# A change to a kernel

A Trainium2 kernel in raw Bass. Each change is traced through the code before it is run; then its result is given, and at the end why.

## The kernel

This version passes the check below. Parts that the changes do not touch are left out, as marked.

~~~python
import math
from contextlib import ExitStack
import concourse.bass as bass
from concourse import mybir
P = 128
F32 = mybir.dt.float32
F32R = mybir.dt.float32r
BF16 = mybir.dt.bfloat16
I32 = mybir.dt.int32
U32 = mybir.dt.uint32
ALU = mybir.AluOpType
ACT = mybir.ActivationFunctionType
# ... lines 13 to 16 left out
H = 256
HEADS = 4
DH = H // HEADS
R = 64
LOT = 10
GROUP = 4
BLOCK_TILES = 8
BLOCK = P * BLOCK_TILES
class Turns:
    def __init__(self, eng, name):
        self.eng = eng
        self.now, self.next, self.now16, self.next16 = (
            eng.alloc_register(f"{name}_{x}") for x in ("now", "next", "now16", "next16"))
        self.before, self.after, self.before16 = (eng.alloc_register(f"{name}_{x}") for x in ("before", "after", "before16"))
        for reg, start in ((self.before, 0), (self.now, 1), (self.next, 2), (self.after, 3), (self.before16, 0), (self.now16, 16), (self.next16, 32)):
            eng.reg_mov(reg, start)
        self.tiles, self.tiles_before = (eng.alloc_register(f"{name}_{x}") for x in ("tiles", "tiles_before"))
        self.reached = eng.alloc_register(f"{name}_reached")
        eng.reg_mov(self.tiles, LOT)
        eng.reg_mov(self.tiles_before, 0)
    def tile(self, j):
        return self.eng.snap(self.tiles, min_val=LOT) + (j + 1)
    def tile_before(self, j):
        return self.eng.snap(self.tiles_before, min_val=0) + (j + 1)
    def reach(self, j):
        self.eng.reg_add(self.reached, self.tiles, j + 1)
        return self.reached
    def reach_before(self, j):
        self.eng.reg_add(self.reached, self.tiles_before, j + 1)
        return self.reached
    def step(self):
        self.eng.reg_add(self.tiles, self.tiles, LOT)
        self.eng.reg_add(self.tiles_before, self.tiles_before, LOT)
        for reg, by in ((self.before, 1), (self.now, 1), (self.next, 1), (self.after, 1), (self.before16, 16), (self.now16, 16), (self.next16, 16)):
            self.eng.reg_add(reg, reg, by)
def gnn_kernel(nc, x, src_tiles, dst_tiles, edge_weight_tiles, src_first, dst_first, edge_attr_t,
               weight, attn_l, attn_r, ln_g, ln_b, wqkv_t, bqkv, wo_t, bo, wd_t, bd, out):
    N = x.shape[0]
    E = edge_attr_t.shape[1]
    BLOCKS = -(-E // BLOCK)
    TILES = -(-N // (P * LOT)) * LOT
    NP = TILES * P
    assert NP >= N + P, "a window that starts at the last node stays in the tables"
    LOTS = TILES // LOT
    FULL, REST = N // P, N % P
    TAB = H + 2 * HEADS
# ... lines 63 to 69 stand in the diff
        def keep(name, shape, dt):
            return top.enter_context(nc.sbuf_tensor(name, shape, dt))
        x_sb = keep("x_sb", [P, TILES, H], F32)
        ident = keep("ident", [P, P], F32)
        ident_bf = keep("ident_bf", [P, P], BF16)
        iota = keep("iota", [P, P], F32)
        steps = keep("steps", [P, 64], F32)
        wqkv = keep("wqkv", [P, 2, 3 * H], F32)
        bias_qkv = keep("bias_qkv", [P, 3 * H], F32)
        wo = keep("wo", [P, 2, H], F32)
        bo_rep = keep("bo_rep", [P, H], F32)
        src_idx = keep("src_idx", [P, BLOCKS * BLOCK_TILES], I32)
# ... lines 82 to 88 left out
        with nc.cleanup_on_exit(), ExitStack() as ctx:
            def sb(name, shape, dt):
                return ctx.enter_context(nc.sbuf_tensor(name, shape, dt))
            def psum(name, shape, dt):
                return ctx.enter_context(nc.psum_tensor(name, shape, dt))
            def sem(name):
                return nc.alloc_semaphore(name=name)
# ... lines 96 to 132 left out
            go = sem("go")
            angle_ready, sine_ready, bd_zero = sem("angle_ready"), sem("sine_ready"), sem("bd_zero")
            landed, stored = ([sem(f"{n}{j}") for j in range(LOT)] for n in ("landed", "stored"))
            turned, turned_copied, projected, projected_copied, out_free = (
                sem(n) for n in ("turned", "turned_copied", "projected", "projected_copied", "out_free"))
            with nc.Block() as block:
                @block.sync
                def _(sp):
# ... lines 141 to 149 left out
                    with sp.Fori(0, LOTS) as lot:
                        for j in range(LOT):
                            reached = turn.reach(j)
# ... lines 153 to 165 left out
                def _(pool):
# ... lines 167 to 181 left out
                    def load(row, j, rows):
                        reached = turn.reach_before(j)
# ... lines 184 to 237 left out
                def _(pe):
# ... lines 239 to 242 left out
                    def turn_tile(j, lands):
# ... lines 244 to 246 left out
                        for k in range(2):
                            last = nc.tensor.transpose(turned_ps[:, j % 2, k * P:(k + 1) * P], x_in[:, j, k * P:(k + 1) * P], ident[:])
                        last.then_inc(turned, 1)
                    def lot_products(lands):
                        turn_tile(0, lands[0])
                        for j in range(LOT):
# ... lines 253 to 256 left out
                            for k in range(2):
                                last = nc.tensor.matmul(xt_ps[:, j % 2, 0:TAB], x_t[:, j % 2, k * P:(k + 1) * P], w_ext[:, k, :], start=(k == 0), stop=(k == 1))
# ... lines 259 to 266 left out
                    for part, (a, b) in enumerate(((0, 512), (512, 768))):
                        for k in range(2):
                            last = nc.tensor.matmul(bias_ps[part][:, 0:b - a], b_wide[:, k, :], wqkv[:, k, a:b], start=(k == 0), stop=(k == 1))
                        last.then_inc(bias_done, 1)
                @block.vector
                def _(dve):
# ... lines 273 to 281 left out
                    for a in range(2):
                        for k in range(2):
                            last = nc.vector.tensor_tensor(w_attn[:, a, k, :], w_ext[:, k, 0:H], attn[:, a, :], ALU.mult)
                    then(last)
                    for a in range(2):
                        for k in range(2):
                            last = nc.vector.tensor_reduce(w_ext[:, k, H + a * HEADS:H + (a + 1) * HEADS],
# ... lines 289 to 350 left out
class Scope:
    def __init__(self, nc, ctx, prefix):
        self.nc, self.ctx, self.prefix = nc, ctx, prefix
    def sb(self, name, shape, dt):
        return self.ctx.enter_context(self.nc.sbuf_tensor(self.prefix + name, shape, dt))
    def psum(self, name, shape, dt):
        return self.ctx.enter_context(self.nc.psum_tensor(self.prefix + name, shape, dt))
    def sem(self, name):
        return self.nc.alloc_semaphore(name=self.prefix + name)
    def sems(self, name, n):
        return [self.sem(f"{name}{j}") for j in range(n)]
def layer0(nc, a):
    x_sb, ident, wqkv, bias_qkv, first_idx = (a[n] for n in ("x_sb", "ident", "wqkv", "bias_qkv", "first_idx"))
    xt_tab, q_tab, kv_tab, TILES, LOTS, TAB = (a[n] for n in ("xt_tab", "q_tab", "kv_tab", "TILES", "LOTS", "TAB"))
    with nc.cleanup_on_exit(), ExitStack() as ctx:
        scope = Scope(nc, ctx, "l0_")
        sb, psum, sem, sems = scope.sb, scope.psum, scope.sem, scope.sems
        idx = sb("idx", [P, 2, LOT], I32)
# ... lines 369 to 379 left out
        inverse = sb("inverse", [P, LOT], F32)
        rstd = sb("rstd", [P, LOT], F32)
        shift = sb("shift", [P, LOT], F32)
# ... lines 383 to 389 stand in the diff
        kv_ps = psum("kv_ps", [P, 2, 2 * H], F32)
        src_landed, dst_landed = sems("src_landed", LOT), sems("dst_landed", LOT)
        idx_ready, scored, leaked, topped, centred, exped, totalled, inverted, alpha_ready = (
            sem(n) for n in ("idx_ready", "scored", "leaked", "topped", "centred", "exped", "totalled", "inverted", "alpha_ready"))
        weighed_ready, mixed_ready, sum_ready, stat_ready, x1_ready, stat2_ready, normed_ready = (
            sem(n) for n in ("weighed", "mixed", "sum", "stat", "x1", "stat2", "normed_ready"))
# ... lines 396 to 403 stand in the diff
            @block.gpsimd
            def _(pool):
                turn = Turns(pool, "pool_l0")
                pool.sem_inc(go, 1)
                for s in [idx_ready]:
                    pool.sem_inc(s, 1)
                with pool.Fori(0, LOTS) as lot:
                    pool.wait_ge(scored, turn.now)
                    pool.wait_ge(weighed_ready, turn.tile_before(LOT - 1))
                    nc.gpsimd.tensor_copy(idx[:], first_idx[:, :, bass.ds(lot * LOT, LOT)]).then_inc(idx_ready, 1)
                    pool.wait_ge(go, 1)
                    pool.wait_ge(idx_ready, turn.next)
                    for j in range(LOT):
                        pool.indirect_dma_start(by_src[:, j, :], None, xt_tab,
                                                bass.IndirectOffsetOnAxis(ap=idx[:, 0, j:j + 1], axis=0)).then_inc(src_landed[j], 16)
                        reached = turn.reach_before(j)
                        pool.wait_ge(go, 1)
                        pool.wait_ge(weighed_ready, reached)
                        pool.indirect_dma_start(by_dst[:, j, :], None, xt_tab,
                                                bass.IndirectOffsetOnAxis(ap=idx[:, 1, j:j + 1], axis=0)).then_inc(dst_landed[j], 16)
                    turn.step()
            @block.sync
            def _(sp):
                turn = Turns(sp, "sp_l0")
                sp.sem_inc(out_free, 2 * LOT)
                def release(j):
                    sp.wait_ge(stored[j], turn.now16)
                    sp.wait_ge(stored2[j], turn.now16)
                    sp.sem_inc(out_free, 1)
                with sp.Fori(0, LOTS) as lot:
# ... lines 434 to 441 stand in the diff
                        sp.dma_start(kv_tab[bass.ds(lot * (LOT * P) + j * P, P), :], kv_out[:, j, :]).then_inc(stored2[j], 16)
                        if j >= 4:
                            release(j - 4)
# ... lines 445 to 448 left out
            def _(pe):
                turn = Turns(pe, "pe_l0")
                pe.sem_inc(turned, LOT)
                pe.sem_inc(q_done, LOT)
                pe.sem_inc(kv_done, 2 * LOT)
                with pe.Fori(0, LOTS) as lot:
                    def turn_tile(j):
                        pe.wait_ge(normed_ready, turn.tile(j))
                        wait_slot(pe, turned_copied, j, turn)
                        for k in range(2):
                            last = nc.tensor.transpose(turned_ps[:, j % 2, k * P:(k + 1) * P], normed[:, j, k * P:(k + 1) * P], ident[:])
                        last.then_inc(turned, 1)
                    turn_tile(0)
                    for j in range(LOT):
                        if j + 1 < LOT:
                            turn_tile(j + 1)
                        pe.wait_ge(turned_copied, turn.tile(j))
                        wait_slot(pe, q_copied, j, turn)
                        for k in range(2):
                            last = nc.tensor.matmul(q_ps[:, j % 2, 0:H], normed_t[:, j % 2, k * P:(k + 1) * P], wqkv[:, k, 0:H],
                                                    start=(k == 0), stop=(k == 1))
                        last.then_inc(q_done, 1)
                        wait_slot(pe, kv_copied, j, turn)
                        for k in range(2):
                            last = nc.tensor.matmul(kv_ps[:, j % 2, :], normed_t[:, j % 2, k * P:(k + 1) * P], wqkv[:, k, H:3 * H],
                                                    start=(k == 0), stop=(k == 1))
                        last.then_inc(kv_done, 1)
                    turn.step()
            @block.scalar
            def _(act):
# ... lines 479 to 485 stand in the diff
                    if j >= 2:
                        act.wait_ge(kv_done, turn.tile(j - 2))
# ... lines 488 to 493 stand in the diff
                    nc.scalar.activation(prob[:], score[:], ACT.Exp).then_inc(exped, 1)
                def root(inverses, scales):
                    act.wait_ge(inverses, turn.next)
                    nc.scalar.activation(rstd[:], inverse[:], ACT.Sqrt).then_inc(scales, 1)
                def first_norm(lot):
                    root(inverse_ready, rstd_ready)
                    act.wait_ge(shift_ready, turn.next)
                    for j in range(LOT):
                        nc.scalar.activation(x_sb[:, bass.ds(lot * LOT + j, 1), :].rearrange("p a c -> p (a c)"), summed[:, j, :], ACT.Identity,
                                             bias=shift[:, j:j + 1], scale=rstd[:, j:j + 1]).then_inc(x1_ready, 1)
                def second_norm(lot):
                    root(inverse2_ready, rstd2_ready)
                    act.wait_ge(shift2_ready, turn.next)
                    for j in range(LOT):
                        reached = turn.reach_before(j)
                        act.wait_ge(go, 1)
                        act.wait_ge(turned, reached)
                        nc.scalar.activation(normed[:, j, :],
                                             x_sb[:, bass.ds(lot * LOT + j, 1), :].rearrange("p a c -> p (a c)"), ACT.Identity,
                                             bias=shift[:, j:j + 1], scale=rstd[:, j:j + 1]).then_inc(normed_ready, 1)
                probabilities()
                first_norm(0)
                second_norm(0)
# ... lines 517 to 545 stand in the diff
                        dve.wait_ge(dst_landed[j], turn.now16)
                    nc.vector.tensor_tensor(score[:], by_src[:, :, H:H + HEADS], by_dst[:, :, H + HEADS:], ALU.add).then_inc(scored, 1)
                    dve.wait_ge(scored, turn.next)
                    nc.vector.scalar_tensor_tensor(out=leaky[:], in0=score[:], scalar=SLOPE, in1=score[:], op0=ALU.mult, op1=ALU.max).then_inc(leaked, 1)
# ... lines 550 to 552 left out
                    nc.vector.tensor_tensor(score[:], leaky[:], top_score[:].unsqueeze(2).broadcast_to([P, LOT, HEADS]), ALU.subtract).then_inc(centred, 1)
                    dve.wait_ge(exped, turn.next)
                    nc.vector.tensor_reduce(total[:], prob[:], AX.X, ALU.add).then_inc(totalled, 1)
# ... lines 556 to 558 left out
                    nc.vector.tensor_tensor(leaky[:], prob[:], top_score[:].unsqueeze(2).broadcast_to([P, LOT, HEADS]), ALU.mult).then_inc(alpha_ready, 1)
                    dve.wait_ge(alpha_ready, turn.next)
                def scale_and_shift(aggregated, added_eps, inverses, scales, shifts):
                    dve.wait_ge(aggregated, turn.next)
                    nc.vector.tensor_scalar(shift[:], mean_var[:, :, 1], EPS, None, ALU.add).then_inc(added_eps, 1)
# ... lines 564 to 566 left out
                    nc.vector.scalar_tensor_tensor(out=shift[:], in0=mean_var[:, :, 0], scalar=-1.0, in1=rstd[:], op0=ALU.mult, op1=ALU.mult).then_inc(shifts, 1)
                def mix(lot, lagged):
                    for i in range(LOT + 4):
                        if i < LOT:
                            nc.vector.tensor_tensor(weighed[:, i % 3, :].rearrange("p (h d) -> p h d", h=HEADS),
                                                    by_dst[:, i, 0:H].rearrange("p (h d) -> p h d", h=HEADS),
                                                    leaky[:, i, :].unsqueeze(2).broadcast_to([P, HEADS, DH]), ALU.mult).then_inc(weighed_ready, 1)
                        if 0 <= i - 1 < LOT:
                            j = i - 1
                            dve.wait_ge(weighed_ready, turn.tile(j))
                            nc.vector.tensor_reduce(mixed[:, j % 3, :], weighed[:, j % 3, :].rearrange("p (h d) -> p d h", h=HEADS), AX.X, ALU.add).then_inc(mixed_ready, 1)
                        if 0 <= i - 2 < LOT:
                            j = i - 2
                            dve.wait_ge(mixed_ready, turn.tile(j))
                            dve.wait_ge(x1_ready, turn.tile_before(j))
                            nc.vector.tensor_tensor(summed[:, j, :].rearrange("p (h d) -> p h d", h=HEADS),
                                                    x_sb[:, bass.ds(lot * LOT + j, 1), :].rearrange("p a (h d) -> p (a h) d", h=HEADS),
                                                    mixed[:, j % 3, :].unsqueeze(1).broadcast_to([P, HEADS, DH]), ALU.add).then_inc(sum_ready, 1)
                        if 0 <= i - 3 < LOT:
                            j = i - 3
                            dve.wait_ge(sum_ready, turn.tile(j))
                            nc.vector.bn_stats(stats[:, j, :], summed[:, j, :]).then_inc(stat_ready, 1)
                        if 0 <= i - 4 < LOT:
                            j = i - 4
                            reached = turn.reach(j)
                            dve.wait_ge(go, 1)
                            dve.wait_ge(stat_ready, reached)
# ... lines 594 to 599 stand in the diff
                    dve.wait_ge(normed_ready, turn.tile_before(LOT - 1))
                    mix(lot, lagged)
# ... lines 602 to 607 stand in the diff
                            dve.wait_ge(go, 1)
                            dve.wait_ge(x1_ready, reached)
                            nc.vector.bn_stats(stats[:, i, :], x_sb[:, bass.ds(lot * LOT + i, 1), :].rearrange("p a c -> p (a c)")).then_inc(stat2_ready, 1)
                        if i >= 1:
                            reached = turn.reach(i - 1)
                            dve.wait_ge(go, 1)
                            dve.wait_ge(stat2_ready, reached)
# ... lines 615 to 631 stand in the diff
    q_tab, kv_tab, sum_tab, edge_attr_t, NP, N, E, BLOCKS = (
        a[n] for n in ("q_tab", "kv_tab", "sum_tab", "edge_attr_t", "NP", "N", "E", "BLOCKS"))
    T, G = BLOCK_TILES, GROUP
    HALF = BLOCK // 2
    with nc.cleanup_on_exit(), ExitStack() as ctx:
        scope = Scope(nc, ctx, "e_")
        sb, psum, sem, sems = scope.sb, scope.psum, scope.sem, scope.sems
        attr = sb("attr", [P, 2, HALF], F32)
        high = sb("high", [P, 2, HALF], F32R)
        low = sb("low", [P, 2, HALF], F32R)
# ... lines 642 to 657 stand in the diff
        attn = sb("attn", [P, 2, G], F32)
        sums = sb("sums", [P, H], F32)
        gate_ps = [psum(f"gate_ps{s}", [P, 2 * H], F32) for s in range(2)]
        q_ps = psum("q_ps", [P, T, H], F32)
        hot_ps = psum("hot_ps", [P, G, P], BF16)
        sum_ps = psum("sum_ps", [P, H], F32)
        attr_top, attr_bottom = sems("attr_top", 2), sems("attr_bottom", 2)
        q_landed = sem("q_landed")
# ... lines 666 to 677 stand in the diff
        sums_2 = sem("sums_2")
        go = sem("go")
        zeroed, dummy_gathers, ready = sem("zeroed"), sem("dummy_gathers"), sem("ready")
        def visits(eng, t):
            return eng.value_load(walk[0:1, 0, bass.ds(t, 1)], min_val=1, max_val=-(-N // P))
        def window_row(eng, first, r):
            return nc.s_assert_within(first + r * P, 0, NP - P,
                                      skip_runtime_bounds_check_because="a window starts at or below the largest dst")
# ... lines 686 to 689 left out
        with nc.Block() as block:
            @block.sync
            def _(sp):
                turn = Turns(sp, "sp_e")
                def load_attr(g, first):
                    sp.wait_ge(go, 1)
                    sp.wait_ge(high_ready[g], turn.now)
                    sp.wait_ge(low_ready[g], turn.now)
                    part = edge_attr_t[:, bass.ds(first + g * HALF, HALF)]
# ... lines 699 to 701 left out
                with sp.Fori(0, BLOCKS) as t:
                    n = visits(sp, t)
                    node = sp.value_load(walk[0:1, 1, bass.ds(t, 1)], min_val=0, max_val=N - 1)
                    edge = sp.value_load(walk[0:1, 2, bass.ds(t, 1)], min_val=0, max_val=E - BLOCK)
# ... lines 706 to 714 stand in the diff
            @block.gpsimd
# ... lines 716 to 732 stand in the diff
                nc.gpsimd.memset(low[:].bitcast(F32), 0.0).then_inc(dummy_gathers, 1)
                pool.wait_ge(dummy_gathers, 2)
                nc.gpsimd.memset(low[64:65, :, :].bitcast(F32), 1.0).then_inc(dummy_gathers, 1)
# ... lines 736 to 765 stand in the diff
                for group in (gate_done, q_done, hot_turned):
                    for s in group:
                        pe.sem_inc(s, 1)
                for s in summed_2:
# ... lines 770 to 779 stand in the diff
                    for k in range(g * G, g * G + G):
                        last = nc.tensor.transpose(hot_ps[:, k % G, :], hot[:, k, :], ident_bf[:])
                    last.then_inc(hot_turned[g], 1)
                def gate(k):
                    g = k // G
                    if k % G == 0:
                        pe.wait_ge(high_ready[g], turn.next)
                        pe.wait_ge(low_ready[g], turn.next)
                    if k >= 2:
                        pe.wait_ge(gate_ready[k - 2], turn.next)
                    else:
                        pe.wait_ge(gate_ready[T - 2 + k], turn.now)
                    cols = slice((k % G) * P, (k % G + 1) * P)
                    nc.tensor.matmul(gate_ps[k % 2][:], high[:, g, cols], wd_hi_lo[:], start=True, stop=False)
# ... lines 794 to 808 stand in the diff
                    with pe.Fori(0, n):
                        for g in range(2):
                            for j in range(G):
# ... lines 812 to 817 left out
                        turn.step()
                for k in range(T):
                    segment_sum(k)
# ... lines 821 to 827 stand in the diff
                    act.wait_ge(attr_top[g], landed)
                    act.wait_ge(attr_bottom[g], landed)
                    act.wait_ge(gate_done[G * g + G - 1], used)
                    nc.scalar.copy(tiled(high[:, g, :]), columns(attr[:, g, :])).then_inc(high_ready[g], 1)
                def weigh(k):
                    act.wait_ge(attn_2[k // G], turn.next)
                    act.wait_ge(summed_2[k], turn.now)
# ... lines 835 to 848 stand in the diff
                    act.wait_ge(summed_2[T - 1], turn.next)
# ... lines 850 to 862 stand in the diff
                                weigh(2 * k + 1)
                            tile(k)
                            if k == 1:
                                round_attr(1, turn.now16, turn.now)
# ... lines 867 to 869 left out
                        for k in range(G, T):
                            if k < G + 2:
                                weigh(2 * k - G)
                                weigh(2 * k - G + 1)
                            tile(k)
                            if k == G + 1:
# ... lines 876 to 882 stand in the diff
                        turn.step()
                for k in range(G):
                    weigh(k)
                second_silu()
                for k in range(G, T):
                    weigh(k)
                take_sums()
# ... lines 890 to 930 stand in the diff
                    nc.vector.tensor_tensor(tiled(low[0:R, g, :]), columns(attr[0:R, g, :]), tiled(high[0:R, g, :]), ALU.subtract).then_inc(low_ready[g], 1)
                used_before = [turn.now]
                dve.wait_ge(zeroed, 1)
                low_attr(0, turn.next)
                with dve.Fori(0, BLOCKS) as t:
                    n = visits(dve, t)
                    with dve.Fori(0, n) as r:
                        nc.vector.tensor_scalar(place[:], dst_f[:, bass.ds(t * T, T)], window_f[:, bass.ds(t, 1)],
                                                steps[:, bass.ds(r, 1)], ALU.subtract, ALU.subtract).then_inc(place_ready, 1)
                        for j in range(G):
                            edges(G + j)
                            if j == 0:
                                attend(0)
# ... lines 944 to 952 stand in the diff
                        for j in range(G):
                            edges(j)
                            if j == 0:
                                attend(1)
                                dve.wait_ge(attn_2[0], turn.next)
                                dve.wait_ge(attn_2[1], turn.next)
                                nc.vector.tensor_copy(cut_now[:].rearrange("p g j -> p (g j)"), cut[:, bass.ds(t * T, T)])
# ... lines 960 to 970 left out
def output_stage(nc, a):
    x_sb, ident, wo, bo_rep, sum_tab, out, TILES, LOTS, N = (
        a[n] for n in ("x_sb", "ident", "wo", "bo_rep", "sum_tab", "out", "TILES", "LOTS", "N"))
    with nc.cleanup_on_exit(), ExitStack() as ctx:
        scope = Scope(nc, ctx, "o_")
        sb, psum, sem, sems = scope.sb, scope.psum, scope.sem, scope.sems
        sums = sb("sums", [P, LOT, H], F32)
# ... lines 978 to 988 left out
        landed, stored, go = sems("landed", LOT), sems("stored", LOT), sem("go")
        turned, turned_copied, done, biased, sum_ready, stat_ready, result_ready, result_free = (
            sem(n) for n in ("turned", "turned_copied", "done", "biased", "sum_ready", "stat_ready", "result_ready", "result_free"))
        var_ready, padded, inverse_ready, rstd_ready, shift_ready = (
            sem(n) for n in ("var_ready", "padded", "inverse_ready", "rstd_ready", "shift_ready"))
        with nc.Block() as block:
            @block.sync
            def _(sp):
                turn = Turns(sp, "sp_o")
                with sp.Fori(0, LOTS) as lot:
                    for j in range(LOT):
                        reached = turn.reach_before(j)
# ... lines 1001 to 1005 left out
            def _(pool):
# ... lines 1007 to 1009 left out
                def store(row, j, rows):
                    reached = turn.reach(j)
# ... lines 1012 to 1034 left out
            def _(pe):
# ... lines 1036 to 1038 left out
                def turn_tile(j):
                    pe.wait_ge(landed[j], turn.now16)
                    wait_slot(pe, turned_copied, j, turn)
                    for k in range(2):
                        last = nc.tensor.transpose(turned_ps[:, j % 2, k * P:(k + 1) * P], sums[:, j, k * P:(k + 1) * P], ident[:])
                    last.then_inc(turned, 1)
                with pe.Fori(0, LOTS):
                    turn_tile(0)
                    for j in range(LOT):
# ... lines 1048 to 1051 left out
                        for k in range(2):
                            last = nc.tensor.matmul(out_ps[:, j % 2, 0:H], sums_t[:, j % 2, k * P:(k + 1) * P], wo[:, k, :],
# ... lines 1054 to 1057 left out
            def _(act):
# ... lines 1059 to 1062 left out
                def copy_turned(j):
                    act.wait_ge(turned, turn.tile(j))
                    wait_slot(act, done, j, turn)
                    nc.scalar.copy(sums_t[:, j % 2, :], turned_ps[:, j % 2, 0:H]).then_inc(turned_copied, 1)
# ... lines 1067 to 1132 left out
    tiles = -(-n_nodes // (P * LOT)) * LOT
# ... lines 1134 to 1136 left out
        last = values[n_edges - BLOCK:].reshape(1, 2, P, GROUP)
# ... lines 1138 to 1162 left out
~~~

## The check

Each version is built for the chip and then run in the instruction-level simulator with its race detector on. The run must end, and the outputs must be finite and agree with the reference within bounds. A version can fail by a data race, a semaphore race, a deadlock, NaN or inf, wrong values, a read of memory that it has not written, or a refusal by the build. The simulator fills memory that was never written with NaN and refuses most reads of bytes that still belong to an earlier tile.

## Change 1, to the kernel above

~~~diff
--- before.py
+++ after.py
@@ -63,7 +63,7 @@
     MASKED = BLOCKS * BLOCK - E
     HALF = BLOCK // 2
     xt_tab = nc.dram_tensor("xt_tab", (NP, TAB), F32, kind="Internal").ap()
-    q_tab = nc.dram_tensor("q_tab", (NP, H), F32, kind="Internal").ap()
+    q_tab = nc.dram_tensor("q_tab", (NP, 2 * H), F32, kind="Internal").ap()
     kv_tab = nc.dram_tensor("kv_tab", (NP, 2 * H), F32, kind="Internal").ap()
     sum_tab = nc.dram_tensor("sum_tab", (NP, H), F32, kind="Internal").ap()
     with ExitStack() as top:
@@ -383,7 +383,8 @@
         summed = sb("summed", [P, LOT, H], F32)
         normed = sb("normed", [P, LOT, H], F32)
         normed_t = sb("normed_t", [P, 2, 2 * P], F32)
-        q_out = sb("q_out", [P, LOT, H], F32)
+        q_full = sb("q_full", [P, LOT, H], F32)
+        q_out = sb("q_out", [P, LOT, 2 * H], F32R)
         kv_out = sb("kv_out", [P, LOT, 2 * H], F32)
         turned_ps = psum("turned_ps", [P, 2, 512], F32)
         q_ps = psum("q_ps", [P, 2, 512], F32)
@@ -396,8 +397,8 @@
         var_ready, inverse_ready, rstd_ready, shift_ready, var2_ready, inverse2_ready, rstd2_ready, shift2_ready = (
             sem(n) for n in ("var_ready", "inverse_ready", "rstd_ready", "shift_ready", "var2_ready", "inverse2_ready", "rstd2_ready", "shift2_ready"))
         padded, padded2 = sem("padded"), sem("padded2")
-        turned, turned_copied, q_done, kv_done, q_copied, kv_copied, out_free = (
-            sem(n) for n in ("turned", "turned_copied", "q_done", "kv_done", "q_copied", "kv_copied", "out_free"))
+        turned, turned_copied, q_done, kv_done, q_copied, q_high, q_low, kv_copied, out_free = (
+            sem(n) for n in ("turned", "turned_copied", "q_done", "kv_done", "q_copied", "q_high", "q_low", "kv_copied", "out_free"))
         stored, stored2 = sems("stored", LOT), sems("stored2", LOT)
         go = sem("go")
         with nc.Block() as block:
@@ -434,8 +435,8 @@
                     for j in range(LOT):
                         reached = turn.reach(j)
                         sp.wait_ge(go, 1)
-                        sp.wait_ge(q_copied, reached)
-                        sp.dma_start(q_tab[bass.ds(lot * (LOT * P) + j * P, P), :], q_out[:, j, :]).then_inc(stored[j], 16)
+                        sp.wait_ge(q_low, reached)
+                        sp.dma_start(q_tab[bass.ds(lot * (LOT * P) + j * P, P), :], q_out[:, j, :].bitcast(F32)).then_inc(stored[j], 16)
                         reached = turn.reach(j)
                         sp.wait_ge(go, 1)
                         sp.wait_ge(kv_copied, reached)
@@ -479,7 +480,7 @@
                 turn = Turns(act, "act_l0")
                 for s in (exped, rstd_ready, rstd2_ready):
                     act.sem_inc(s, 1)
-                for s in (turned_copied, x1_ready, normed_ready):
+                for s in (turned_copied, x1_ready, normed_ready, q_high):
                     act.sem_inc(s, LOT)
                 def copy_turned(j):
                     act.wait_ge(turned, turn.tile_before(j))
@@ -488,6 +489,9 @@
                     else:
                         act.wait_ge(kv_done, turn.tile_before(LOT - 2 + j))
                     nc.scalar.copy(normed_t[:, j % 2, :], turned_ps[:, j % 2, 0:H]).then_inc(turned_copied, 1)
+                def round_q(j):
+                    act.wait_ge(q_copied, turn.tile_before(j))
+                    nc.scalar.copy(q_out[:, j, 0:H], q_full[:, j, :]).then_inc(q_high, 1)
                 def probabilities():
                     act.wait_ge(centred, turn.next)
                     act.wait_ge(alpha_ready, turn.now)
@@ -517,29 +521,41 @@
                 turn.step()
                 with act.Fori(1, LOTS) as lot:
                     probabilities()
-                    for j in range(6):
-                        copy_turned(j)
+                    for j in range(7):
+                        if j < 6:
+                            copy_turned(j)
+                        if j >= 1:
+                            round_q(j - 1)
                     first_norm(lot)
-                    for j in range(6, LOT):
-                        copy_turned(j)
+                    for j in range(6, LOT + 1):
+                        if j < LOT:
+                            copy_turned(j)
+                        if j >= 7:
+                            round_q(j - 1)
                     second_norm(lot)
                     turn.step()
-                for j in range(LOT):
-                    copy_turned(j)
+                for j in range(LOT + 1):
+                    if j < LOT:
+                        copy_turned(j)
+                    if j >= 1:
+                        round_q(j - 1)
             @block.vector
             def _(dve):
                 turn = Turns(dve, "dve_l0")
                 for s in (scored, leaked, topped, centred, totalled, inverted, alpha_ready, var_ready, padded, inverse_ready, shift_ready,
                           var2_ready, padded2, inverse2_ready, shift2_ready):
                     dve.sem_inc(s, 1)
-                for s in (weighed_ready, mixed_ready, sum_ready, stat_ready, stat2_ready, q_copied, kv_copied):
+                for s in (weighed_ready, mixed_ready, sum_ready, stat_ready, stat2_ready, q_copied, q_low, kv_copied):
                     dve.sem_inc(s, LOT)
                 def evacuate(j):
                     dve.wait_ge(q_done, turn.tile_before(j))
                     dve.wait_ge(out_free, turn.tile_before(j))
-                    nc.vector.tensor_tensor(q_out[:, j, :], q_ps[:, j % 2, 0:H], bias_qkv[:, 0:H], ALU.add).then_inc(q_copied, 1)
+                    nc.vector.tensor_tensor(q_full[:, j, :], q_ps[:, j % 2, 0:H], bias_qkv[:, 0:H], ALU.add).then_inc(q_copied, 1)
                     dve.wait_ge(kv_done, turn.tile(j))
                     nc.vector.tensor_tensor(kv_out[:, j, :], kv_ps[:, j % 2, :], bias_qkv[:, H:3 * H], ALU.add).then_inc(kv_copied, 1)
+                def low_q(j):
+                    dve.wait_ge(q_high, turn.tile_before(j))
+                    nc.vector.tensor_tensor(q_out[:, j, H:2 * H], q_full[:, j, :], q_out[:, j, 0:H], ALU.subtract).then_inc(q_low, 1)
                 def alphas():
                     for j in range(LOT):
                         dve.wait_ge(src_landed[j], turn.now16)
@@ -594,6 +610,8 @@
                             last = nc.vector.bn_aggr(mean_var[:, j, :], stats[:, j, :])
                         if lagged and i >= 2 and i % 2 == 0 and i // 2 - 1 < 6:
                             evacuate(i // 2 - 1)
+                            if i >= 6:
+                                low_q(i // 2 - 3)
                     last.then_inc(var_ready, 1)
                 def front(lot, lagged):
                     alphas()
@@ -602,6 +620,8 @@
                     scale_and_shift(var_ready, padded, inverse_ready, rstd_ready, shift_ready)
                     if lagged:
                         evacuate(6)
+                        low_q(4)
+                        low_q(5)
                     for i in range(LOT + 1):
                         if i < LOT:
                             reached = turn.reach(i)
@@ -615,17 +635,24 @@
                             last = nc.vector.bn_aggr(mean_var[:, i - 1, :], stats[:, i - 1, :])
                         if lagged and i == 5:
                             evacuate(7)
+                            low_q(6)
                     last.then_inc(var2_ready, 1)
                     scale_and_shift(var2_ready, padded2, inverse2_ready, rstd2_ready, shift2_ready)
                     if lagged:
                         evacuate(8)
+                        low_q(7)
                         evacuate(9)
+                        low_q(8)
+                        low_q(9)
                     turn.step()
                 front(0, False)
                 with dve.Fori(1, LOTS) as lot:
                     front(lot, True)
-                for j in range(LOT):
-                    evacuate(j)
+                for j in range(LOT + 1):
+                    if j < LOT:
+                        evacuate(j)
+                    if j >= 1:
+                        low_q(j - 1)
 def edge_stage(nc, a):
     ident_bf, iota, steps, src_idx, dst_f, cut, window_f, walk, wd_hi_lo, wd_bias = (
         a[n] for n in ("ident_bf", "iota", "steps", "src_idx", "dst_f", "cut", "window_f", "walk", "wd_hi_lo", "wd_bias"))
@@ -642,16 +669,13 @@
         idx = sb("idx", [P, T], I32)
         kv = sb("kv", [P, T, 2 * H], F32)
         gates = sb("gates", [P, T, 2 * H], F32)
-        q_win = sb("q_win", [P, H], F32)
-        q_high = sb("q_high", [P, H], F32R)
-        q_low = sb("q_low", [P, H], F32R)
+        q_win = sb("q_win", [P, 2 * H], F32R)
         place = sb("place", [P, T], F32)
         hot = sb("hot", [P, T, P], BF16)
         hot_t = sb("hot_t", [P, T, P], F32R)
         weighed_hot = sb("weighed_hot", [P, T, P], F32)
-        qk = sb("qk", [P, 2, H], F32)
+        gated = sb("gated", [P, T, 2 * H], F32)
         product = sb("product", [P, H], F32)
-        message = sb("message", [P, T, H], F32)
         dot = sb("dot", [P, 2, G], F32)
         silu_dot = sb("silu_dot", [P, 2, G], F32)
         cut_now = sb("cut_now", [P, 2, G], F32)
@@ -666,12 +690,10 @@
         kv_landed = sems("kv_landed", T)
         added = sem("added")
         high_ready, low_ready = sems("high_ready", 2), sems("low_ready", 2)
-        q_high_ready, q_low_ready, idx_ready, place_ready = (
-            sem(n) for n in ("q_high_ready", "q_low_ready", "idx_ready", "place_ready"))
+        idx_ready, place_ready = sems("idx_ready", 2), sem("place_ready")
         gate_done, gate_ready, q_done = (sems(n, T) for n in ("gate_done", "gate_ready", "q_done"))
         hot_ready, hot_turned, hot_t_ready = (sems(n, 2) for n in ("hot_ready", "hot_turned", "hot_t_ready"))
-        qk_ready, message_ready, kv_used = (sems(n, T) for n in ("qk_ready", "message_ready", "kv_used"))
-        dot_ready = sems("dot_ready", 2)
+        gated_ready, dotted = (sems(n, T) for n in ("gated_ready", "dotted"))
         silu_first, silu_second_2 = sem("silu_first"), sem("silu_second_2")
         attn_2 = sems("attn_2", 2)
         weighed_2, summed_2 = sems("weighed_2", T), sems("summed_2", T)
@@ -706,9 +728,8 @@
                     with sp.Fori(0, n) as r:
                         load_attr(0, edge)
                         sp.wait_ge(go, 1)
-                        sp.wait_ge(q_high_ready, turn.now)
-                        sp.wait_ge(q_low_ready, turn.now)
-                        sp.dma_start(q_win[:], q_tab[bass.ds(window_row(sp, node, r), P), :]).then_inc(q_landed, 16)
+                        sp.wait_ge(q_done[T - 1], turn.now)
+                        sp.dma_start(q_win[:].bitcast(F32), q_tab[bass.ds(window_row(sp, node, r), P), :]).then_inc(q_landed, 16)
                         load_attr(1, edge)
                         turn.step()
                 load_attr(0, 0)
@@ -716,17 +737,29 @@
             def _(pool):
                 turn = Turns(pool, "pool_e")
                 pool.sem_inc(go, 1)
-                row_before = pool.alloc_register("pool_row_before")
+                row_before, row_two_before = (pool.alloc_register(f"pool_{n}") for n in ("row_before", "row_two_before"))
                 pool.reg_mov(row_before, 0)
-                pool.sem_inc(idx_ready, 1)
+                pool.reg_mov(row_two_before, 0)
+                for s in idx_ready:
+                    pool.sem_inc(s, 1)
                 def gather(k):
                     pool.indirect_dma_start(kv[:, k, :], None, kv_tab,
                                             bass.IndirectOffsetOnAxis(ap=idx[:, k:k + 1], axis=0)).then_inc(kv_landed[k], 16)
-                def add_sums():
+                def gather_group(g, t):
+                    tiles = range(g * G, (g + 1) * G)
+                    for k in tiles:
+                        pool.wait_ge(kv_landed[k], turn.now16)
+                    nc.gpsimd.tensor_copy(idx[:, g * G:(g + 1) * G], src_idx[:, bass.ds(t * T + g * G, G)]).then_inc(idx_ready[g], 1)
                     pool.wait_ge(go, 1)
-                    pool.wait_ge(sums_2, turn.next)
-                    pool.wait_ge(added, turn.now16)
-                    row = nc.s_assert_within(pool.snap(row_before), 0, NP - P,
+                    pool.wait_ge(idx_ready[g], turn.next)
+                    for k in tiles:
+                        pool.wait_ge(go, 1)
+                        pool.wait_ge(gated_ready[k], turn.now)
+                        gather(k)
+                def add_sums(row, ready):
+                    pool.wait_ge(go, 1)
+                    pool.wait_ge(sums_2, ready)
+                    row = nc.s_assert_within(pool.snap(row), 0, NP - P,
                                              skip_runtime_bounds_check_because="it is a window's first row")
                     pool.dma_start(sum_tab[bass.ds(row, P), :], sums[:], accum_op=ALU.add).then_inc(added, 16)
                 nc.gpsimd.tensor_copy(idx[:], src_idx[:, 0:T]).then_inc(dummy_gathers, 1)
@@ -736,30 +769,24 @@
                 pool.wait_ge(dummy_gathers, 3)
                 nc.gpsimd.memset(low[96:97, :, :].bitcast(F32), 1.0).then_inc(zeroed, 1)
                 pool.wait_ge(zeroed, 1)
-                for k in range(G, T):
+                for k in range(T):
                     gather(k)
                 pool.wait_ge(ready, 1)
-                pool.dma_start(sum_tab[0:P, :], sums[:], accum_op=ALU.add).then_inc(added, 16)
                 with pool.Fori(0, BLOCKS) as t:
                     n = visits(pool, t)
                     node = pool.value_load(walk[0:1, 1, bass.ds(t, 1)], min_val=0, max_val=N - 1)
                     with pool.Fori(0, n) as r:
-                        for k in range(G, T):
-                            pool.wait_ge(kv_landed[k], turn.now16)
-                        nc.gpsimd.tensor_copy(idx[:], src_idx[:, bass.ds(t * T, T)]).then_inc(idx_ready, 1)
-                        pool.wait_ge(go, 1)
-                        pool.wait_ge(idx_ready, turn.next)
-                        for k in range(T):
-                            pool.wait_ge(go, 1)
-                            pool.wait_ge(kv_used[k], turn.now)
-                            gather(k)
-                        add_sums()
+                        gather_group(0, t)
+                        add_sums(row_two_before, turn.now)
+                        gather_group(1, t)
+                        pool.reg_mov(row_two_before, row_before)
                         pool.reg_mov(row_before, window_row(pool, node, r))
                         turn.step()
-                add_sums()
+                add_sums(row_two_before, turn.now)
+                add_sums(row_before, turn.next)
                 pool.wait_ge(added, turn.next16)
                 for k in range(T):
-                    pool.wait_ge(kv_landed[k], turn.now16 if k >= G else turn.before16)
+                    pool.wait_ge(kv_landed[k], turn.now16)
             @block.tensor
             def _(pe):
                 turn = Turns(pe, "pe_e")
@@ -770,10 +797,10 @@
                     pe.sem_inc(s, 1)
                 def segment_sum(k):
                     pe.wait_ge(weighed_2[k], turn.next)
-                    pe.wait_ge(message_ready[k], turn.now)
+                    pe.wait_ge(gated_ready[k], turn.now)
                     if k == 0:
                         pe.wait_ge(sums_2, turn.now)
-                    nc.tensor.matmul(sum_ps[:], weighed_hot[:, k, :], message[:, k, :], start=(k == 0), stop=(k == T - 1)).then_inc(summed_2[k], 1)
+                    nc.tensor.matmul(sum_ps[:], weighed_hot[:, k, :], gated[:, k, H:2 * H], start=(k == 0), stop=(k == T - 1)).then_inc(summed_2[k], 1)
                 def turn_hot(g):
                     pe.wait_ge(hot_ready[g], turn.next)
                     pe.wait_ge(hot_t_ready[1 - g], turn.next if g else turn.now)
@@ -794,15 +821,13 @@
                     nc.tensor.matmul(gate_ps[k % 2][:], low[:, g, cols], wd_bias[:], start=False, stop=True).then_inc(gate_done[k], 1)
                 def gather_q(k):
                     if k == 0:
-                        pe.wait_ge(q_high_ready, turn.next)
-                        pe.wait_ge(q_low_ready, turn.next)
+                        pe.wait_ge(q_landed, turn.now16)
                     if k % G == 0:
                         pe.wait_ge(hot_t_ready[k // G], turn.next)
                     if k % 2 == 0:
-                        pe.wait_ge(qk_ready[k], turn.now)
-                        pe.wait_ge(qk_ready[k + 1], turn.now)
-                    nc.tensor.matmul(q_ps[:, k, :], hot_t[:, k, :], q_high[:], start=True, stop=False)
-                    nc.tensor.matmul(q_ps[:, k, :], hot_t[:, k, :], q_low[:], start=False, stop=True).then_inc(q_done[k], 1)
+                        pe.wait_ge(dotted[k + 1], turn.now)
+                    nc.tensor.matmul(q_ps[:, k, :], hot_t[:, k, :], q_win[:, 0:H], start=True, stop=False)
+                    nc.tensor.matmul(q_ps[:, k, :], hot_t[:, k, :], q_win[:, H:2 * H], start=False, stop=True).then_inc(q_done[k], 1)
                 pe.wait_ge(ready, 1)
                 with pe.Fori(0, BLOCKS) as t:
                     n = visits(pe, t)
@@ -821,7 +846,7 @@
             @block.scalar
             def _(act):
                 turn = Turns(act, "act_e")
-                for group in (hot_t_ready, gate_ready, high_ready, [q_high_ready, silu_first, silu_second_2, sums_2], weighed_2):
+                for group in (hot_t_ready, gate_ready, high_ready, [silu_first, silu_second_2, sums_2], weighed_2):
                     for s in group:
                         act.sem_inc(s, 1)
                 def round_attr(g, landed, used):
@@ -835,14 +860,14 @@
                     nc.scalar.activation(weighed_hot[:, k, :], hot[:, k, :], ACT.Copy, scale=attn[:, k // G, k % G:k % G + 1]).then_inc(weighed_2[k], 1)
                 def tile(k):
                     act.wait_ge(gate_done[k], turn.next)
-                    act.wait_ge(kv_used[k], turn.now)
+                    act.wait_ge(gated_ready[k], turn.now)
                     nc.scalar.activation(gates[:, k, :], gate_ps[k % 2][:], ACT.Silu).then_inc(gate_ready[k], 1)
                 def copy_hot(g):
                     act.wait_ge(hot_turned[g], turn.next)
                     act.wait_ge(q_done[g * G + G - 1], turn.now)
                     nc.scalar.copy(hot_t[:, g * G:(g + 1) * G, :], hot_ps[:]).then_inc(hot_t_ready[g], 1)
                 def second_silu():
-                    act.wait_ge(dot_ready[1], turn.now)
+                    act.wait_ge(dotted[T - 1], turn.now)
                     act.wait_ge(attn_2[1], turn.now)
                     nc.scalar.activation(silu_dot[:, 1, :], dot[:, 1, :], ACT.Silu).then_inc(silu_second_2, 1)
                 def take_sums():
@@ -850,13 +875,11 @@
                     act.wait_ge(added, turn.now16)
                     nc.scalar.copy(sums[:], sum_ps[:]).then_inc(sums_2, 1)
                 act.wait_ge(ready, 1)
+                nc.scalar.preload_act_table(ACT.Silu)
                 round_attr(0, turn.now16, turn.now)
                 with act.Fori(0, BLOCKS) as t:
                     n = visits(act, t)
                     with act.Fori(0, n):
-                        act.wait_ge(q_landed, turn.now16)
-                        act.wait_ge(q_done[T - 1], turn.now)
-                        nc.scalar.copy(q_high[:], q_win[:]).then_inc(q_high_ready, 1)
                         for k in range(G):
                             if k < 2:
                                 weigh(2 * k)
@@ -876,7 +899,7 @@
                                 round_attr(0, turn.next16, turn.next)
                             if k == G + 2:
                                 copy_hot(1)
-                        act.wait_ge(dot_ready[0], turn.next)
+                        act.wait_ge(dotted[G - 1], turn.next)
                         act.wait_ge(attn_2[0], turn.next)
                         nc.scalar.activation(silu_dot[:, 0, :], dot[:, 0, :], ACT.Silu).then_inc(silu_first, 1)
                         take_sums()
@@ -890,41 +913,36 @@
             @block.vector
             def _(dve):
                 turn = Turns(dve, "dve_e")
-                for group in ([place_ready, q_low_ready, dot_ready[0]], low_ready, hot_ready, attn_2,
-                              qk_ready[:G], message_ready[:G], kv_used[:G]):
+                for group in ([place_ready], low_ready, hot_ready, attn_2, gated_ready[:G], dotted[:G]):
                     for s in group:
                         dve.sem_inc(s, 1)
-                for t in (hot, silu_dot, cut_now, gates, message, sums, q_ps):
+                for t in (hot, silu_dot, cut_now, gates, gated, sums, q_ps):
                     last = nc.vector.memset(t[:], 0.0)
                 last.then_inc(ready, 1)
                 def edges(k):
                     g = k // G
                     done = turn.now if g else turn.next
-                    dve.wait_ge(kv_used[(k - 2) % T], turn.next if 2 <= k < G else turn.now)
-                    dve.wait_ge(kv_landed[k], turn.now16)
-                    dve.wait_ge(q_done[k + 1 - k % 2], done)
-                    nc.vector.tensor_tensor(qk[:, k % 2, :], kv[:, k, 0:H], q_ps[:, k, :], ALU.mult).then_inc(qk_ready[k], 1)
+                    dve.wait_ge(kv_landed[k], turn.now16 if g else turn.next16)
                     dve.wait_ge(gate_ready[k], done)
                     dve.wait_ge(summed_2[k], done)
-                    nc.vector.tensor_tensor(message[:, k, :], kv[:, k, H:2 * H], gates[:, k, H:2 * H], ALU.mult).then_inc(message_ready[k], 1)
-                    dve.wait_ge(qk_ready[k], done)
+                    nc.vector.tensor_tensor(gated[:, k, :], kv[:, k, :], gates[:, k, :], ALU.mult).then_inc(gated_ready[k], 1)
+                    dve.wait_ge(q_done[k + 1 - k % 2], done)
+                    dve.wait_ge(gated_ready[k], done)
                     if k % G == 0:
                         dve.wait_ge(silu_second_2 if g else silu_first, turn.now)
-                    nc.vector.tensor_tensor_reduce(product[:], qk[:, k % 2, :], gates[:, k, 0:H], 1.0, 0.0,
-                                                   ALU.mult, ALU.add, dot[:, g, k % G:k % G + 1]).then_inc(kv_used[k], 1)
-                    if k % G == G - 1:
-                        dve.wait_ge(kv_used[k], done)
-                        dve.sem_inc(dot_ready[g], 1)
+                    nc.vector.tensor_tensor_reduce(product[:], gated[:, k, 0:H], q_ps[:, k, :], 1.0, 0.0,
+                                                   ALU.mult, ALU.add, dot[:, g, k % G:k % G + 1]).then_inc(dotted[k], 1)
                 def attend(g):
                     dve.wait_ge(silu_second_2 if g else silu_first, turn.next if g else turn.now)
                     for k in range(G):
                         dve.wait_ge(weighed_2[g * G + k], turn.now)
                     nc.vector.tensor_tensor(attn[:, g, :], silu_dot[:, g, :], cut_now[:, g, :], ALU.mult).then_inc(attn_2[g], 1)
                 def one_hot(g):
+                    tiles = slice(g * G, (g + 1) * G)
                     for k in range(g * G, (g + 1) * G):
                         dve.wait_ge(weighed_2[k], turn.next)
-                        last = nc.vector.tensor_scalar(hot[:, k, :], iota[:], place[:, k:k + 1], None, ALU.is_equal)
-                    last.then_inc(hot_ready[g], 1)
+                    nc.vector.tensor_tensor(hot[:, tiles, :], iota[:].unsqueeze(1).broadcast_to([P, G, P]),
+                                            place[:, tiles].unsqueeze(2).broadcast_to([P, G, P]), ALU.is_equal).then_inc(hot_ready[g], 1)
                 def low_attr(g, used):
                     dve.wait_ge(high_ready[g], used)
                     dve.wait_ge(gate_done[G * g + G - 1], used_before[0])
@@ -944,9 +962,6 @@
                                 dve.wait_ge(place_ready, turn.next)
                             if j == 1:
                                 one_hot(0)
-                            if j == 0:
-                                dve.wait_ge(q_high_ready, turn.next)
-                                nc.vector.tensor_tensor(q_low[:], q_win[:], q_high[:], ALU.subtract).then_inc(q_low_ready, 1)
                             if j == 2:
                                 used_before[0] = turn.now
                                 low_attr(1, turn.next)
~~~

### Trace

1. Hunks in order.
 - 63: `q_tab` becomes `(NP, 2 * H)`.
 - 383: new `q_full` [P,10,256] F32; `q_out` becomes [P,10,512] F32R.
 - 396: semaphores `q_high`, `q_low` appear.
 - 434: the sync store waits on `q_low` and bitcasts `q_out`.
 - 479, 488: ACT starts `q_high` at LOT; `round_q(j)` is new.
 - 517: ACT interleaves `round_q` with `copy_turned`. DVE starts `q_low`, retargets `evacuate` to `q_full`, and gains `low_q`.
 - 594, 602, 615: DVE places `low_q` calls between evacuations, and in the tail loop.
 - 642, 666: edge buffers `q_win` F32R [P,512], `gated` [P,8,512]; `qk`, `message`, `q_high`, `q_low` go. `idx_ready` becomes two, `gated_ready`/`dotted` replace four groups.
 - 706, 716, 736: `q_win` load waits on `q_done[T - 1]`; pool gathers by group; sums are added two rows late; the dummy add goes.
 - 770, 794, 821 to 876: PE and ACT waits change, PE's matmuls read `gated` and the halves of `q_win`, ACT's copy into `q_high` goes with its two waits, and `preload_act_table` is added.
 - 890, 944: DVE `edges` multiplies k and v together, then reduces against `q_ps`; `one_hot` is one instruction.

2. Operands. `q_tab` rows are 512 floats. The store moves `q_out[:, j, :].bitcast(F32)`, [128,512], into 128 rows of 512; the load writes `q_win[:].bitcast(F32)`, [128,512]. Both sides are F32, so no cast is asked of the HWDGE queue. The `tensor_tensor_reduce` reads `q_ps` as its only PSUM tensor, which fits the Trainium skill's PSUM page rule of at most one PSUM tensor input per VectorE instruction. Layer 0 grows by 20 KiB per partition, the edge stage by about 5 KiB; declarations are left out, so no total can be formed.

3. Counts in layer 0, first lagged lot (lot 1). ACT and DVE have each stepped once, so `tiles_before` = 10. `q_copied` starts at LOT = 10, and evacuating tile j brings it to 11 + j. `round_q(j)` waits for `turn.tile_before(j)` = 11 + j. `q_high` starts at 10 and reaches 11 + j, which `low_q(j)` awaits. Sync is in its lot 0 with `tiles` = 10, waiting for `q_low` at 11 + j. The values agree.

4. Can `q_full[j]` be overwritten while ACT or DVE reads it? In lot 2 `evacuate(j)` waits `out_free` at 21 + j. It starts at 20, and `release(j)` follows `stored[j]`, which follows `q_low`, which follows `q_high`. Both readers are finished by then. `dve.wait_ge(out_free, turn.tile_before(j))` closes the question.

5. Does the first half of a lagged lot move? ACT: copy 0, copy 1, round 0, copy 2, round 1, ..., copy 5, round 4, round 5, then `first_norm`. DVE in `mix`: evacuate 0 at i=2, 1 at i=4, 2 and `low_q(0)` at i=6, and so on to 5 and `low_q(3)` at i=12.
 - Evacuate 2 needs `q_done` of tile 2, which needs copy 2, which stands behind round 0; round 0 needs evacuate 0, done at i=2.
 - `low_q(0)` needs round 0, right behind copy 1.
 - Last: round 5 needs evacuate 5 at i=12, which stands inside `mix`, before `scale_and_shift(var_ready, ...)`. ACT therefore reaches `first_norm` and its `root`.
 The first half runs through.

6. Second half. DVE: evacuate 6, `low_q(4)`, `low_q(5)`, the statistics loop with evacuate 7 and `low_q(6)` at i=5, then `scale_and_shift(var2_ready, padded2, inverse2_ready, rstd2_ready, shift2_ready)`, and only then evacuate 8, `low_q(7)`, evacuate 9, `low_q(8)`, `low_q(9)`.
 ACT after `first_norm`: copy 6; copy 7, round 6; copy 8, round 7; copy 9, round 8; round 9; then `second_norm`.
 - Round 6: evacuate 6 needs copy 6, issued earlier. Passes.
 - Round 7: evacuate 7 needs copy 7 and PE's tile 7. Passes. `low_q(6)` needs round 6. Passes.
 - Round 8: it waits `q_copied` >= 10 + 9 = 19. After evacuate 7 the count is 18. The only source of the 19th is evacuate 8.

7. Can evacuate 8 be issued while ACT stands at round 8? DVE must first finish `scale_and_shift`. Its last printed instruction has `in1=rstd[:]` and signals `shifts`. `rstd` is written by ACT's `root`: `nc.scalar.activation(rstd[:], inverse[:], ACT.Sqrt).then_inc(scales, 1)`. For this norm that is `root(inverse2_ready, rstd2_ready)`, the first statement of `second_norm`, which ACT issues after round 9. Lines 564 to 566, between the added EPS and the use of `rstd`, are left out. They must turn the variance into `inverse`, which ACT awaits; `scales` is a parameter with no printed use in the function, and the DVE read of ACT's `rstd` in a version that passes a race detector needs an ordering from it.
 The cycle is: ACT round 8 waits for DVE evacuate 8; DVE evacuate 8 stands behind the wait for `rstd2_ready`; `rstd2_ready` comes from ACT `second_norm`, behind round 8. The skill calls ScalarE and VectorE queues strict FIFO, so neither side can skip ahead.

8. Did the former code have the same cycle? ACT then issued copies 6 to 9 and `second_norm`. Copy 9 needs `turned` of tile 9 and `kv_done` of tile 7. PE issues `turn_tile(9)` before tile 8's products, after tile 7's, which need evacuate 5. No copy needed evacuate 8. The cycle comes from `round_q(8)` and `round_q(9)`.

9. Is the loop entered? `with act.Fori(1, LOTS)` runs if LOTS >= 2, which is N above 1152. The case's N is not printed; the lot machinery and prologue make a single lot unlikely. The tail loop alternates evacuate j, `low_q(j - 1)` against copy j, round j-1, which runs through.

10. Edge stage, sums. `added` in trip 1: `sums_2` starts at 1, so `add_sums(row_two_before, turn.now)` fires and gives 16, which `take_sums` awaits. Each later add waits on a `sums_2` that followed the former `added`. After V trips, two final adds make V + 2, matching `turn.next16`.

11. Edge stage, gathers and `gated`. Eight initial gathers give 16 each; group waits are `now16` in pool, `next16` for g=0 in DVE, whose tiles 0 to 3 follow the trip's gather. `gated[k]` is rewritten after `summed_2[k]`. `hot` is guarded by `weighed_2[k]` waits for all four tiles. No stronger fault is seen.

12. Weighing. The edge and layer 0 counts agree, and the data guards hold. The ordering cycle in step 7 is certain on every schedule once a second lot exists, and it is met in layer 0, before the edge stage. The remaining doubt is the size of N and the three omitted lines. The forecast is a deadlock.

Verdict before the run: it deadlocks (chance of passing: 5 in 100).

### Result

The version deadlocked.

~~~text
DeadlockException: Deadlock detected!
simulate(): machine quiescent with 7 timeline(s) still parked — deadlock:
  Core 0: ACT waits for DVE, DVE waits for ACT.
  The program has branches, so an instruction said to be still to come may never run.
  Core 0: ACT is stuck at I-2317 (TensorCopy, kernel.py:494): l0_q_copied (Sem150) is 18 and must be >= 19. DVE I-3090 (TensorTensor, kernel.py:553) adds 1 on each pass of its loop, and DVE is stuck in that loop at I-3675; 19 more instructions would add to it.
  Core 0: DVE is stuck at I-3675 (TensorScalarPtr, kernel.py:583): l0_rstd2_ready (Sem142) is 2 and must be >= 3. ACT I-2325 (Activation, kernel.py:501) would add 1, but comes 3 instructions after I-2317, where ACT is stuck.
  Core 0: PE is stuck at I-6441 (FusedRegOps, just before kernel.py:460): l0_normed_ready (Sem135) is 20 and must be >= 21. ACT I-2330 (Activation, kernel.py:515) would add 1, but comes 6 instructions after I-2317, where ACT is stuck; 9 more instructions would add to it.
  Core 0: SP is stuck at I-6437 (FusedRegOps, just before kernel.py:439): l0_q_low (Sem152) is 17 and must be >= 18. DVE I-3276 (TensorTensor, kernel.py:558) adds 1 on each pass of its loop, and DVE is stuck in that loop at I-3675; 19 more instructions would add to it.
  Core 0: PL is stuck at I-6426 (FusedRegOps, just before kernel.py:414): l0_scored (Sem121) is 3 and must be >= 4. DVE I-3027 (TensorTensor, kernel.py:563) adds 1 on each pass of its loop, and DVE is stuck in that loop at I-3675.
~~~

## Trying a fix

Step 7 found this cycle: ACT's `l0_q_copied` 18 against 19 is `round_q(8)` waiting for `evacuate(8)`; DVE's `l0_rstd2_ready` 2 against 3 is its wait for `second_norm`. Rounds 8 and 9 must follow `second_norm` on ACT, as evacuations 8 and 9 follow `scale_and_shift` on DVE.

~~~diff
--- before.py
+++ after.py
@@ -528,10 +528,11 @@
                             round_q(j - 1)
                     first_norm(lot)
-                    for j in range(6, LOT + 1):
-                        if j < LOT:
-                            copy_turned(j)
-                        if j >= 7:
+                    for j in range(6, LOT):
+                        copy_turned(j)
+                        if 7 <= j < LOT - 1:
                             round_q(j - 1)
                     second_norm(lot)
+                    for j in range(LOT - 2, LOT):
+                        round_q(j)
                     turn.step()
                 for j in range(LOT + 1):
~~~

ACT reaches `second_norm` after rounds 6 and 7, whose evacuations DVE issues earlier. DVE then passes `rstd2_ready`, evacuates 8 and 9, and rounds 8 and 9 answer `low_q(8)` and `low_q(9)` before either engine steps. All ten rounds per lot remain, so no count changes, and buffers are untouched. The doubt is the edge stage, which this deadlock hid: its waits agree where printed, but several lines are left out. Chance of passing: 82 in 100.

The patched version passed the check.

The pass confirms that `round_q(8)` and `round_q(9)` may stand behind `second_norm(lot)`, and shows no further fault; the patched version was not run on a chip. It cures the cycle, giving up those two roundings' place ahead of `second_norm`. "Rounds 8 and 9 must follow `second_norm`" is too strong: issuing `evacuate(8)` and `evacuate(9)` before the second `scale_and_shift` would also break it. The edge hunks passed together; none was tested alone.

## Why change 1 failed

The deciding rule is in-order issue on each engine: a wait parks everything issued behind it. The Trainium skill's TensorE and PSUM pages call the ScalarE and VectorE queues strict FIFO, and the code gives the two orders. Before the change ACT had no `round_q`, so nothing it issued ahead of `second_norm` needed `evacuate(8)` or `evacuate(9)`. A chip would hang too (not run).

The trace in hindsight. Steps 6 and 7 decided it.

Step 9 is false: "LOTS >= 2, which is N above 1152". `TILES = -(-N // (P * LOT)) * LOT` gives a second lot only for N above 1280; from 1153 to 1280 LOTS is 1 and the `NP >= N + P` assert refuses.

Step 7 inferred the wait in left-out lines 564 to 566; the message confirms it. The doubt about lot count is settled: the pool waits for `scored` >= 4, its fourth pass, so there are at least four lots. The pass of the patched version also bears out the weighing of the edge stage in steps 10 and 11, as far as this check reaches.

To carry over. When new cross-engine steps are slotted into two in-order streams, write both issue orders side by side for one loop trip and check that no wait placed before a later producer needs something the other engine issues only after awaiting that producer; check the last tiles of each half as well as the first.
